# A change to a kernel

A Trainium2 kernel in raw Bass. Each change is traced through the code before it is run; then its result is given, and at the end why.

## The inputs

The reference program's inputs, by name, type and shape:

~~~text
x: float32 [8, 512, 512]
ctx_1024: float32 [8, 77, 512]
L0_xattn_Wq: float32 [512, 512]
L0_xattn_bq: float32 [512]
L0_xattn_Wk: float32 [512, 512]
L0_xattn_bk: float32 [512]
L0_xattn_Wv: float32 [512, 512]
L0_xattn_bv: float32 [512]
L0_xattn_Wo: float32 [512, 512]
L0_xattn_bo: float32 [512]
L0_ffn_ln1_weight: float32 [512]
L0_ffn_ln1_bias: float32 [512]
L0_ffn_ln2_weight: float32 [512]
L0_ffn_ln2_bias: float32 [512]
L0_ffn_qkv_weight: float32 [768, 512]
L0_ffn_proj_weight: float32 [512, 512]
L0_ffn_router_weight: float32 [512, 8]
L0_ffn_moe_w1: float32 [8, 512, 1024]
L0_ffn_moe_w2: float32 [8, 1024, 512]
~~~

## The kernel

This version passes the check below. Parts that the changes do not touch are left out, as marked.

~~~python
from contextlib import ExitStack
import concourse.bass as bass
from concourse import mybir
F32 = mybir.dt.float32
F32R = mybir.dt.float32r
I32 = mybir.dt.int32
F16 = mybir.dt.float16
ALU = mybir.AluOpType
ACT = mybir.ActivationFunctionType
X = mybir.AxisListType.X
P = 128
S = 8
L = 512
D = 512
KT = D // P
H = 16
DH = D // H
SK = 77
NKV = 4
HQ = H // NKV
QKV = D + 2 * NKV * DH
NC = L // P
NT = S * NC
N = S * L
E = 8
F = 1024
FT = F // P
CAP = 1280
BPE = CAP // P
NBLK = E * BPE
GB = 2
GPE = BPE // GB
NG = E * GPE
EPS = 1e-5
SCALE = float(DH) ** -0.5
MASKED = -2.0 ** 100
TB = 32
FX = 7
HUGE = -3e38
ZW = D + E
BATCH = 8
SMALL_WIDTHS = (("bk", KT), ("bq", KT), ("ln1w", KT), ("ln1b", KT), ("ln2w", KT), ("ln2b", KT), ("wr", KT * E),
                ("ident", P), ("mask", SK), ("blocks", 4))
SMALL_PLACES, SMALL = {}, 0
# ... lines 45 to 47 left out
CONST_WIDTHS = (("ranks", E), ("number", NT), ("ramp", P))
CONST_PLACES, CONSTS = {}, 0
# ... lines 50 to 52 left out
CROSS = 27456
class At:
    def __init__(self, c, off, period=8):
        self.c, self.off, self.period = c, off, period
        self.s = off % period
        self.chunk = c + off // period
    def count(self, k, i=0):
        if isinstance(self.c, int):
            return k * (self.period * self.c + self.off) + i
        return self.c * (k * self.period) + (k * self.off + i)
    def turns(self, ring, k=16, i=0):
        return (self.c * (k * (self.period // ring))) + (k * (self.off // ring) + i)
    def within(self, n):
        return not isinstance(self.c, int) or 0 <= self.period * self.c + self.off < n
def need(engine, sem, value):
    if not isinstance(value, int) or value > 0:
        engine.wait_ge(sem, value)
def need_apart(engine, *waits):
    waits = [(sem, v if isinstance(v, int) else engine.to_reg(v)) for sem, v in waits]
    if not all(isinstance(v, int) for _, v in waits):
        engine.wait_ge(waits[0][0], 1)
    for sem, v in waits:
        need(engine, sem, v)
def bc(ap, axis, shape):
    return ap.unsqueeze(axis).to_broadcast(shape)
def build(nc, a, out):
    x2d = a["x"].rearrange("b l d -> (b l) d")
    out2d = out.rearrange("b l d -> (b l) d")
    z2d = nc.dram_tensor("normed_tokens", [N, ZW], F32, kind="Internal").ap()
    mid = nc.dram_tensor("attended_rows", [N, D], F32, kind="Internal").ap()
    whole = ExitStack()
    with whole:
        def sem(name):
            return whole.enter_context(nc.semaphore(name))
        def keeper(stack):
            def sb(name, shape, dt=F32):
                return stack.enter_context(nc.sbuf_tensor(name, shape, dt))
            return sb
# ... lines 91 to 97 left out
        with lasting:
            weights = expert_weights(a, keeper(lasting), sem)
            xg = keeper(lasting)("xg", [P, 2, GB, ZW])
            rows = keeper(lasting)("rows", [P, NBLK], I32)
# ... lines 102 to 109 left out
        with main:
            build_main(nc, a, x2d, mid, out2d, z2d, small, logits, tops, choice, rows, weights, groups, keeper(main), sem)
        experts = ExitStack()
        with experts:
            build_experts(nc, out2d, z2d, small, rows, weights, groups, keeper(experts), sem)
LP = 4
FF = LP + 10
STEPS = NT + FF + 6
EARLY_LOW = FF
KEY_BANKS = (6, 7, 0, 1, 2, 3, 4, 5)
LATE = NT + LP + 2
FIRST_PIECES = {LATE: (0,), LATE + 2: (1,), LATE + 4: (2,), LATE + 6: (3,), LATE + 8: (4,), LATE + 9: (5,),
                LATE + 10: (6,), LATE + 11: (7,)}
CHOICES = ((STEPS - 6, 0, 27), (STEPS - 2, 27, 31), (STEPS, 31, 32))
COUNTS = {STEPS - 5: (0, 7, 1), STEPS - 4: (7, 15, 1), STEPS - 3: (15, 27, 1), STEPS - 1: (27, 31, 2)}
PASSES = ((0, 0), (0, 1), (1, 0))
def tile(i, lag):
    return i - lag if 0 <= i - lag < NT else None
def psum_jobs(i):
    tx, tq, tp, tw = tile(i, 1), tile(i, 2), tile(i, LP), tile(i, LP + 1)
    fz, fq, fs, fo, ft, fr = (tile(i, FF + n) for n in range(6))
    jobs = [("xt", tx, 0, 1)] + [("pt", tp, j, 0) for j in range(4)] + [("p2t", fo, 0, 0), ("zt", fz, 0, 0)]
    if i % 2 == 0:
        jobs += [("q", tq, 0, 0), ("q", tq, 1, 0)]
    jobs += [("wo", tw, 0, 0), ("s2", fs, 0, 1), ("o2", fo, 0, 1), ("s", tq, 0, 0), ("qkv", fq, 0, 1),
             ("lg", fr, 0, 1), ("qkv", fq, 1, 1)]
    if tq is not None and tq < S:
        jobs += [("val", tq, 0, 1)]
    jobs += [("z2t", ft, 0, 1), ("pv", tp, 0, 1), ("pj", fo, 0, 1)]
    return [job for job in jobs if job[1] is not None]
def own_bank(kind, t, j):
    if kind == "q":
        return j
    if kind in ("pt", "val"):
        return 4 + j % 2
    odd = {"xt": t, "pv": t + LP - 1, "wo": t + LP + 1}[kind] % 2
    return 6 + odd
def psum_plan():
    place, ousted, user, turn = {}, {}, [None] * 8, [0, 0]
    def take(job, banks):
        place[job] = banks[0]
        ousted[job] = [user[b] for b in banks if user[b] is not None]
        for b in banks:
            user[b] = job
# ... lines 154 to 168 left out
def build_main(nc, a, x2d, mid, out2d, z2d, small, logits, tops, choice, row_table, weights, groups, sb, sem):
# ... lines 170 to 195 left out
    def part(start, shape):
        size = 1
        for n in shape:
            size *= n
        names = "abcd"[:len(shape)]
        ap = shared_space[:, start:start + size]
        if len(shape) == 1:
            return ap
        return ap.rearrange(f"p ({' '.join(names)}) -> p {' '.join(names)}",
                            **{n: size_n for n, size_n in zip(names, shape)})
# ... lines 206 to 230 left out
    with main_psum:
        ps = main_psum.enter_context(nc.psum_tensor("main_ps", [P, 8, 512], F32))
        small_in, wv_in, wq_in, wo_in, qkv_in, pj_in, bias_in, tok_in = (
            sem(n) for n in ("small_in", "wv_in", "wq_in", "wo_in", "qkv_in", "pj_in", "bias_in", "tok_in"))
        keys_in = [sem(f"keys_in{k}") for k in range(KT)]
        xa_in = [sem(f"xa_in{n}") for n in range(3)]
        xc_in = [sem(f"xc_in{n}") for n in range(2)]
        fx_in = [sem(f"fx_in{n}") for n in range(FX)]
        x2_out = [sem(f"x2_out{n}") for n in range(2)]
        z2_out = [sem(f"z2_out{n}") for n in range(4)]
        base_out = [sem(f"base_out{n}") for n in range(FX)]
        names = ("tok_done key_mm key_done val_mm val_done wq_hi wq_lo wo_hi wo_lo piece_hi piece_lo "
                 "stat_x rstd_x normed_x xt_mm xt_hi xt_lo q_mm q_evac s_mm shifted exp_done rec_done shared pt_mm "
                 "pt_evac pv_mm o_hi o_lo wo_mm bias_x x2_done stat_f rstd_f shift_f z_done zt_mm y_done z_hi z_lo "
                 "qkv_mm q_turned k_turned v_kept v_spread s2_mm s2_sub exp2 rec2_done shared2 p2t_mm p2t_evac "
                 "o2_mm ao_done a_hi a_lo pj_mm h0_done h1_done stat_h rstd_h z2_done base_done z2t_mm y2_done "
                 "lg_mm lg_evac cleared dve_link pool_link "
                 "consts_done counted gap gap_exp weighed prefixed blks hots tabled xg_cleared").split()
        s = {n: sem(n) for n in names}
        const_in = sem("const_in")
        place, ousted = psum_plan()
        read_out = {
            "key": lambda t, j: (s["key_done"], t + 1), "val": lambda t, j: (s["val_done"], t + 1),
            "pt": lambda t, j: (s["pt_evac"], 4 * t + j + 1), "xt": lambda t, j: (s["xt_lo"], t + 1),
            "zt": lambda t, j: (s["y_done"], 4 * t + 4), "o2": lambda t, j: (s["ao_done"], t + 1),
            "q": lambda t, j: (s["q_evac"], 2 * t + 2 * j + 2), "s2": lambda t, j: (s["s2_sub"], t + 1),
# ... lines 257 to 262 left out
        def bank(kind, t, j=0):
            return ps[:, place[kind, t, j], :]
        def bank_free(pe, kind, t, j=0):
            for old, t_old, j_old in ousted[kind, t, j]:
                pe.wait_ge(*read_out[old](t_old, j_old))
        def row0(t):
            return (t % S) * L + (t // S) * P
        def block_rows(dram, f, j):
            first = (f // 8) * P + (f % 8) * 16 + 4 * j
            return dram.rearrange("(s l) d -> s l d", l=L)[:, first:first + 4, :]
        def link(engine, name, counter, instruction):
            counter[0] += 1
            instruction.then_inc(s[name], 1)
            engine.wait_ge(s[name], counter[0])
        def split_matmuls(pe, dst, lhs, rhs):
            for k in range(KT):
                for n, (l, r) in enumerate(PASSES):
                    last = pe.matmul(dst, lhs(l, k), rhs(r, k), start=k == 0 and n == 0,
                                     stop=k == KT - 1 and n == 2)
            return last
        def parts(ap):
            return ap.rearrange("p (k n) -> p k n", k=KT)
        def weight_piece(i):
            n = i - 3
            if not 0 <= n < 8:
                return None
            if n < 4:
                return n, rqkv[:, n, :], [w[:, n, :] for w in wqkv], qkv_in
            return n, rpj[:, n - 4, :], [w[:, n - 4, :] for w in wpj], pj_in
        def chosen(i):
            for n, (at, first_tile, end) in enumerate(CHOICES):
                if at == i:
                    return n, first_tile, end
            return None
        HC = S * SK // 2
        block = main_psum.enter_context(nc.Block())
        @block.sync
        def _(sp):
            def load_x(t):
                need(sp, s["xt_mm"], t - 2)
                sp.dma_start(xa[:, t % 3, :], x2d[row0(t):row0(t) + P, :]).then_inc(xa_in[t % 3], 16)
            for k in range(KT):
# ... lines 305 to 362 left out
        def _(pool):
            linked = [0]
            def power(dst, var, work):
                link(pool, "pool_link", linked, pool.tensor_scalar(work, var, EPS, None, ALU.add))
                return pool.tensor_tensor(dst, work, expo[:, 0:1], ALU.pow)
            def factors(i):
                f = tile(i, FF - 1)
                if f is not None:
                    pool.wait_ge(s["stat_f"], f + 1)
                    var = mvf[:, f % 2, 1:2]
                    pool.tensor_scalar(wf[:, 0:1], var, 1.0 + EPS, EPS * EPS, ALU.mult, ALU.add)
                    link(pool, "pool_link", linked, pool.tensor_scalar(wf[:, 1:2], var, EPS, None, ALU.add))
                    need(pool, s["h0_done"], f - 7)
                    pool.tensor_tensor(rf[:, f % 8, :], wf[:, :], expo[:, :], ALU.pow).then_inc(s["rstd_f"], 1)
                    pool.wait_ge(s["rstd_f"], f + 1)
                    pool.tensor_scalar(shift[:, f % 8:f % 8 + 1], mvf[:, f % 2, 0:1], rf[:, f % 8, 1:2], -1.0,
                                       ALU.mult, ALU.mult).then_inc(s["shift_f"], 1)
# ... lines 380 to 387 left out
            for i in range(STEPS):
# ... lines 389 to 396 left out
                if f is not None:
                    pool.wait_ge(s["stat_h"], f + 1)
                    power(rh[:, f % 2:f % 2 + 1], mvh[:, f % 2, 1:2], wh[:, :]).then_inc(s["rstd_h"], 1)
                    pool.tensor_tensor(fx[:, f % FX, :], fx[:, f % FX, :], h1[:, f % 4, 0:D], ALU.add)\
                        .then_inc(s["base_done"], 1)
                if i > LATE:
# ... lines 403 to 424 left out
                if t is not None:
                    pool.wait_ge(bias_in, 32)
                    pool.wait_ge(xc_in[t % 2], 16 * (t // 2 + 1))
                    pool.tensor_tensor(xc[:, t % 2, :], xc[:, t % 2, :], bo[:, :], ALU.add).then_inc(s["bias_x"], 1)
                t = tile(i, -1)
                if t is not None and t > 1:
# ... lines 431 to 443 left out
                if f is not None:
                    pool.wait_ge(s["gap_exp"], f + 1)
                    later = ex[:, f % 2:f % 2 + 1]
                    link(pool, "pool_link", linked, pool.tensor_scalar(share_sum[:, :], later, 1.0, None, ALU.add))
                    link(pool, "pool_link", linked,
                         pool.tensor_tensor(share[:, 0:1], share_sum[:, :], expo2[:, :], ALU.pow))
# ... lines 450 to 470 left out
        def _(act):
            def norm_x(t):
                act.wait_ge(s["rstd_x"], t + 1)
                act.activation(xa[:, t % 3, :], xa[:, t % 3, :], ACT.Identity, bias=shift_x[:, t % 2:t % 2 + 1],
                               scale=rx[:, t % 2:t % 2 + 1]).then_inc(s["normed_x"], 1)
# ... lines 476 to 479 left out
            def exponentials(i):
                t = tile(i, 2)
                if t is not None:
                    for half in range(2):
                        act.wait_ge(s["shifted"], 2 * t + half + 1)
                        shares = pr[:, t % 2, 2 * half:2 * half + 2, :, :]
                        act.activation(shares, shares, ACT.Exp, scale=SCALE).then_inc(s["exp_done"], 1)
            def high_halves(i):
                t = tile(i, LP)
                if t is not None:
                    act.wait_ge(s["pv_mm"], t + 1)
                    need(act, s["wo_mm"], t)
                    act.activation(oT[0][:, :, :], parts(bank("pv", t)), ACT.Copy).then_inc(s["o_hi"], 1)
# ... lines 493 to 496 left out
            for i in range(STEPS):
                t = tile(i, 1)
                if t is not None:
                    act.wait_ge(s["xt_mm"], t + 1)
                    need(act, s["q_mm"], 2 * (t // 2))
                    act.activation(xT[0][:, :, (t % 2) * P:(t % 2 + 1) * P], parts(bank("xt", t)), ACT.Copy)\
                        .then_inc(s["xt_hi"], 1)
                if i == 2:
                    act.wait_ge(tok_in, 32)
# ... lines 506 to 608 left out
        def _(dve):
            linked = [0]
            def chained(instruction):
                link(dve, "dve_link", linked, instruction)
            def stats(src, bn, mv):
                chained(dve.bn_stats(bn[:, :], src))
                return dve.bn_aggr(mv, bn[:, :])
            def stats_x(t):
                dve.wait_ge(xa_in[t % 3], 16 * (t // 3 + 1))
                need(dve, s["stat_x"], t)
                need(dve, s["rstd_x"], t - 1)
                stats(xa[:, t % 3, :], bnx, mvx[:, t % 2, :]).then_inc(s["stat_x"], 1)
# ... lines 621 to 623 left out
            def choose(n, a, b):
# ... lines 625 to 628 left out
                for k in range(2):
# ... lines 630 to 634 left out
                    if k == 0:
                        chained(dve.scalar_tensor_tensor(rest[:, a:b, :], hot[:, 0, a:b, :], HUGE, src, ALU.mult,
                                                         ALU.add))
                dve.tensor_tensor(choice["both"][:, a:b, :], hot[:, 0, a:b, :], hot[:, 1, a:b, :], ALU.add)\
                   .then_inc(s["counted"], 1)
            def last_tile(t):
                for k in range(2):
                    src = (rest if k else logits)[:, t, :]
                    chained(dve.scalar_tensor_tensor(equal[:, 0, :], src, tops[:, t, k:k + 1], ranks, ALU.is_equal,
                                                     ALU.mult))
                    chained(dve.tensor_reduce(first[:, k, t:t + 1], equal[:, 0, :], X, ALU.max))
                    chained(dve.tensor_scalar(hot[:, k, t, :], ranks, first[:, k, t:t + 1], None, ALU.is_equal))
                    if k == 0:
                        chained(dve.scalar_tensor_tensor(rest[:, t, :], hot[:, 0, t, :], HUGE, src, ALU.mult, ALU.add))
                dve.tensor_tensor(choice["both"][:, t, :], hot[:, 0, t, :], hot[:, 1, t, :], ALU.add)\
                   .then_inc(s["counted"], 1)
            def find_slots():
# ... lines 652 to 654 left out
                places = ps[:, place["place", 0, 0], 0:NT * E].rearrange("p (t e) -> p t e", e=E)
                chained(dve.tensor_scalar(base, first, -float(BPE), float(E * BPE), ALU.mult, ALU.add))
                dve.wait_ge(s["prefixed"], 1)
                chained(dve.tensor_tensor(product, hot, bc(places, 1, [P, 2, NT, E]), ALU.mult))
                chained(dve.tensor_reduce(within, product, X, ALU.add))
                dve.tensor_scalar(over, within, float(CAP), 1000.0, ALU.is_ge, ALU.mult)
                chained(dve.tensor_copy(wi, within))
                chained(dve.tensor_scalar(ri, wi, P - 1, None, ALU.bitwise_and))
                dve.tensor_tensor(base, base, over, ALU.add)
                chained(dve.tensor_copy(row, ri))
                dve.tensor_copy(choice["row16"], ri)
                chained(dve.tensor_tensor(block_start, within, row, ALU.subtract))
                chained(dve.scalar_tensor_tensor(blk, block_start, 1.0 / P, base, ALU.mult, ALU.add))
            def one_hots():
                row, blk, ramps, number = (choice[c] for c in ("row16", "blk", "ramps", "number"))
# ... lines 670 to 682 left out
            def write_rows():
                table = ps[:, place["table", 0, 0], 0:NBLK]
                empty, negative, token = (choice[c] for c in ("empty", "negative", "token"))
                dve.wait_ge(s["tabled"], 2 * NT // BATCH)
                dve.tensor_scalar(negative, table, 0.0, N / 2.0 - 1, ALU.is_lt, ALU.add)
                chained(dve.tensor_scalar(empty, table, 0.0, 2.0 * N - (N / 2.0 - 1), ALU.is_equal, ALU.mult))
                chained(dve.tensor_tensor(token, table, empty, ALU.add))
                chained(dve.tensor_tensor(token, token, negative, ALU.add))
                chained(dve.tensor_copy(row_table[:, :], token))
            for t in range(2):
# ... lines 693 to 696 left out
            def take_keys(first, end):
                for n in range(first, end):
                    m, h = divmod(n, 2)
                    dve.wait_ge(s["key_mm"], n + 1)
                    dve.tensor_scalar(kT[:, m, h * HC:(h + 1) * HC], bank("key", n)[:, 0:HC], bk[:, m:m + 1], None,
                                      ALU.add).then_inc(s["key_done"], 1)
            def low_halves(i):
                t = tile(i, LP + 1)
                if t is not None:
                    dve.wait_ge(s["o_hi"], t + 1)
                    dve.tensor_tensor(oT[1][:, :, :], parts(bank("pv", t)), oT[0][:, :, :].bitcast(F32),
                                      ALU.subtract).then_inc(s["o_lo"], 1)
                t = tile(i, 1)
                if t is not None:
                    dve.wait_ge(s["xt_hi"], t + 1)
                    half = slice((t % 2) * P, (t % 2 + 1) * P)
                    dve.tensor_tensor(xT[1][:, :, half], parts(bank("xt", t)), xT[0][:, :, half].bitcast(F32),
                                      ALU.subtract).then_inc(s["xt_lo"], 1)
            take_keys(0, 6)
            def stats_f(i):
                f = tile(i, FF - 1)
                if f is not None:
                    dve.wait_ge(fx_in[f % FX], 64 * (f // FX + 1))
                    need(dve, s["shift_f"], f - 1)
                    stats(fx[:, f % FX, :], bnf, mvf[:, f % 2, :]).then_inc(s["stat_f"], 1)
            for i in range(STEPS):
# ... lines 723 to 730 left out
                if f is not None:
                    dve.wait_ge(s["h0_done"], f + 1)
                    dve.wait_ge(s["pj_mm"], f + 1)
                    dve.tensor_tensor(h1[:, f % 4, 0:D], bank("pj", f), h1[:, f % 4, 0:D], ALU.add)\
                       .then_inc(s["h1_done"], 1)
                    dve.wait_ge(s["h1_done"], f + 1)
# ... lines 737 to 741 left out
                if t is not None:
# ... lines 743 to 745 left out
                    need(dve, x2_out[t % 2], 16 * (t // 2))
                    dve.tensor_tensor(x2[:, t % 2, :], bank("wo", t), xc[:, t % 2, :], ALU.add)\
                       .then_inc(s["x2_done"], 1)
                if i > LATE:
                    stats_f(i)
                f = tile(i, FF + 2)
                if f is not None:
# ... lines 753 to 755 left out
                    chained(dve.tensor_reduce(nm2[:, :], scores, X, ALU.max, negate=True))
                    dve.tensor_tensor(p2, scores, bc(nm2[:, :], 2, [P, 16, TB]), ALU.add).then_inc(s["s2_sub"], 1)
                f = tile(i, FF + 3)
                if f is not None:
# ... lines 760 to 763 left out
                if t is not None:
# ... lines 765 to 767 left out
                    if t < S:
                        m = mask.unsqueeze(1).unsqueeze(1).to_broadcast([P, 4, 4, SK])
                        chained(dve.tensor_tensor(scores, scores, m, ALU.add))
                    chained(dve.tensor_reduce(nm[:, :].rearrange("p (b g) -> p b g", b=4), scores, X, ALU.max,
                                              negate=True))
# ... lines 773 to 777 left out
                if t is not None:
                    need(dve, s["pt_mm"], 4 * (t - 1))
                    for half in range(2):
                        dve.tensor_tensor(pr[:, t % 2, 2 * half:2 * half + 2, :, :],
                                          scores[:, 2 * half:2 * half + 2, :, :],
                                          bc(nm[:, 8 * half:8 * half + 8].rearrange("p (b g) -> p b g", b=2), 3,
                                             [P, 2, 4, SK]), ALU.add).then_inc(s["shifted"], 1)
                f = tile(i, FF + 4)
                if f is not None:
# ... lines 787 to 791 left out
                if f is not None:
                    dve.wait_ge(s["exp2"], f + 1)
                    need(dve, s["shared2"], f - 1)
                    chained(dve.tensor_reduce(den2[:, :], p2, X, ALU.add))
                    dve.reciprocal(rec2[:, f % 2, :], den2[:, :]).then_inc(s["rec2_done"], 1)
                t = tile(i, 2)
                if t is not None and t < S:
                    dve.wait_ge(s["val_mm"], t + 1)
                    dve.wait_ge(bias_in, 32)
                    dve.tensor_tensor(va[:, t, :, :], bank("val", t)[0:SK, :].rearrange("p (h d) -> p h d", h=H),
                                      bv.rearrange("p (h d) -> p h d", h=H), ALU.add).then_inc(s["val_done"], 1)
                f = tile(i, FF + 1)
                if f is not None:
# ... lines 805 to 828 left out
                if t is not None:
                    need(dve, s["shared"], 2 * (t - 1))
                    for half in range(2):
                        heads = slice(8 * half, 8 * half + 8)
                        dve.wait_ge(s["exp_done"], 2 * t + half + 1)
                        shares = pr[:, t % 2, 2 * half:2 * half + 2, :, :].rearrange("p b g k -> p (b g) k")
                        chained(dve.tensor_reduce(den[:, heads], shares, X, ALU.add))
                        dve.reciprocal(rec[:, t % 2, heads], den[:, heads]).then_inc(s["rec_done"], 1)
                f = tile(i, FF - 1)
# ... lines 838 to 848 left out
        def _(pe):
            def transposes(kind, t, src):
                bank_free(pe, kind, t)
                for k in range(KT):
                    last = pe.transpose(bank(kind, t)[:, k * P:(k + 1) * P], src[:, k * P:(k + 1) * P], ident)
                return last
# ... lines 855 to 877 left out
            for i in range(STEPS):
                tx, tq, tp, tw = tile(i, 1), tile(i, 2), tile(i, LP), tile(i, LP + 1)
                fz, fq, fs, fo, ft, fr = (tile(i, FF + n) for n in range(6))
                if tx is not None:
                    pe.wait_ge(s["normed_x"], tx + 1)
                    transposes("xt", tx, xa[:, tx % 3, :]).then_inc(s["xt_mm"], 1)
                if tp is not None:
                    for b in range(4):
# ... lines 886 to 897 left out
                if i % 2 == 0 and tq is not None:
                    pe.wait_ge(s["xt_lo"], tq + 2)
                    pe.wait_ge(s["wq_lo"], 1)
                    for j in range(2):
# ... lines 902 to 925 left out
                    pe.wait_ge(s["v_spread"], fo + 1)
                    bank_free(pe, "o2", fo)
                    for g in range(NKV):
                        last = pe.matmul(bank("o2", fo)[:, g * P:(g + 1) * P], p2T[:, g, :],
                                         vbd[:, g, :, :].rearrange("p j d -> p (j d)"), start=True, stop=True)
                    last.then_inc(s["o2_mm"], 1)
                if tq is not None:
                    pe.wait_ge(s["q_evac"], 4 * (tq // 2) + 4)
                    pe.wait_ge(s["key_done"], 8)
                    bank_free(pe, "s", tq)
                    for g in range(4):
                        for b in range(4):
                            rows = slice(b * DH, (b + 1) * DH)
                            last = pe.matmul(ps[:, b, g * SK:(g + 1) * SK],
                                             qT[rows, g, (tq % 2) * P:(tq % 2 + 1) * P],
                                             kT[rows, g, (tq % S) * SK:(tq % S + 1) * SK], start=True, stop=True)
                    last.then_inc(s["s_mm"], 1)
                if fq is not None:
                    pe.wait_ge(s["piece_lo"], 8)
                    pe.wait_ge(s["z_lo"], fq + 1)
                    bank_free(pe, "qkv", fq, 0)
                if fr is not None:
                    pe.wait_ge(s["y2_done"], 4 * fr + 4)
                    bank_free(pe, "lg", fr)
                for k in range(KT):
                    if fq is not None:
                        for n, (l, r) in enumerate(PASSES):
                            last = pe.matmul(bank("qkv", fq, 0), zT[fq % 2][l][:, k, :], wqkv[r][:, k, 0:D],
                                             start=k == 0 and n == 0, stop=k == KT - 1 and n == 2)
                        if k == KT - 1:
                            last.then_inc(s["qkv_mm"], 1)
                    if fr is not None:
                        last = pe.matmul(bank("lg", fr)[:, 0:E], y2[:, k, :], wr[:, k, :], start=k == 0,
                                         stop=k == KT - 1)
                        if k == KT - 1:
                            last.then_inc(s["lg_mm"], 1)
                if fq is not None:
                    bank_free(pe, "qkv", fq, 1)
                    split_matmuls(pe, bank("qkv", fq, 1)[:, 0:QKV - D], lambda h, k: zT[fq % 2][h][:, k, :],
                                  lambda h, k: wqkv[h][:, k, D:QKV]).then_inc(s["qkv_mm"], 1)
                if tq is not None and tq < S:
                    pe.wait_ge(wv_in, 16)
                    bank_free(pe, "val", tq)
                    for k in range(KT):
                        last = pe.matmul(bank("val", tq)[0:SK, :], cT[:, k, tq * SK:(tq + 1) * SK], rv[:, k, :],
                                         start=k == 0, stop=k == KT - 1)
                    last.then_inc(s["val_mm"], 1)
                if ft is not None:
                    pe.wait_ge(s["z2_done"], ft + 1)
                    transposes("z2t", ft, h1[:, ft % 4, 0:D]).then_inc(s["z2t_mm"], 1)
                if tp is not None:
                    pe.wait_ge(s["pt_evac"], 4 * tp + 4)
                    need(pe, s["val_done"], min(tp + 1, S))
                    bank_free(pe, "pv", tp)
                    for g in range(4):
                        for b in range(4):
                            last = pe.matmul(bank("pv", tp)[b * DH:(b + 1) * DH, g * P:(g + 1) * P],
                                             va[:, tp % S, 4 * g + b, :], pT[:, b, g, :], start=True, stop=True)
                    last.then_inc(s["pv_mm"], 1)
                if fo is not None:
                    pe.wait_ge(s["a_lo"], fo + 1)
                    bank_free(pe, "pj", fo)
                    split_matmuls(pe, bank("pj", fo), lambda h, k: aT[h][:, k, :], lambda h, k: wpj[h][:, k, :])\
                        .then_inc(s["pj_mm"], 1)
                if i in COUNTS:
                    count_places(*COUNTS[i])
            count_places(NT - 1, NT, len(CHOICES)).then_inc(s["prefixed"], 1)
            for old, t_old, j_old in ousted["table", 0, 0]:
                pe.wait_ge(*read_out[old](t_old, j_old))
            for b in range(2 * NT // BATCH):
                pe.wait_ge(s["hots"], b + 1)
                for n in range(BATCH):
                    last = pe.matmul(ps[:, place["table", 0, 0], 0:NBLK], choice["hot_row"][:, b % 2, :, n],
                                     choice["hot_blk"][:, b % 2, :, n], start=b == 0 and n == 0,
                                     stop=b == 2 * NT // BATCH - 1 and n == BATCH - 1)
                last.then_inc(s["tabled"], 1)
def routing_buffers(sb):
    buffers = {"consts": sb("consts", [P, CONSTS]), "orders": sb("orders", [P, 3 * P], F16),
               "ramps": sb("ramps", [P, P, BATCH], F16), "number": sb("number16", [P, NT], F16),
               "row16": sb("row16", [P, 2, NT], F16), "blk": sb("blk", [P, 2, NT], F16), "both": sb("both", [P, NT, E], F16),
               "hot_row": sb("hot_row", [P, 2, P, BATCH], F16),
               "is_blk": sb("is_blk", [P, 2, NBLK, BATCH], F16), "hot_blk": sb("hot_blk", [P, 2, NBLK, BATCH], F16),
               "equal": sb("equal", [P, NT, E]), "hot": sb("hot", [P, 2, NT, E]), "rest": sb("rest", [P, NT, E]),
               "product": sb("product", [P, 2 * NT * E]), "empty": sb("empty", [P, NBLK]),
               "negative": sb("negative", [P, NBLK]), "token": sb("token", [P, NBLK])}
    for name in ("first", "within", "row", "over", "base", "block_start"):
        buffers[name] = sb(name, [P, 2, NT])
    for name in ("wi", "ri"):
        buffers[name] = sb(name, [P, 2, NT], I32)
    return {name: buffer[tuple(slice(None) for _ in buffer.shape)] for name, buffer in buffers.items()}
CH = 8
PER = 2 * GPE
TURN = (2, 3, 1, 4, 0)
def table_col(g, b):
    e, turn = divmod(g.s, GPE)
    at = At(g.c, g.off - turn + TURN[turn], PER)
    return at.count(GB, b)
def expert_weights(a, sb, sem):
    w1 = [[sb(f"w1_0{h}", [P, KT, F], F32R) for h in range(2)]]
    w2 = [[sb(f"w2_0{h}", [P, FT, D], F32R) for h in range(2)]]
    raw = sb("raw", [P, 2, F])
    raw_in = [sem(f"raw_in{i}") for i in range(2)]
    s = {n: sem("e_" + n) for n in ("w_hi", "w_lo", "fc1_mm", "fc2_mm")}
    def weight_piece(p, half, j):
        if j < 4:
            return w1[p][half][:, j, :]
        return w2[p][half][:, 2 * (j - 4):2 * (j - 4) + 2, :].rearrange("p f n -> p (f n)")
    def weights_free(engine, c, p, j):
        if isinstance(c, int) and c == 0:
            return
        last = At(c, GPE * p - GPE - 1, PER)
        if j < 4:
            engine.wait_ge(s["fc1_mm"], last.count(4, 4))
        else:
            engine.wait_ge(s["fc2_mm"], last.count(GB, GB))
    def load(sp, e, c, p, j):
        n = At(c, CH * p + j, 2 * CH)
        need(sp, s["w_lo"], n.count(1, -1))
        if j < 4:
            sp.dma_start(raw[:, j % 2, :], a["L0_ffn_moe_w1"].rearrange("e (k p) f -> (e k) p f", p=P)
                         [bass.ds(e * KT + j, 1), :, :].rearrange("a p f -> (a p) f"))\
              .then_inc(raw_in[j % 2], 16)
        else:
            src = a["L0_ffn_moe_w2"].rearrange("e (q f p) n -> (e q) p f n", f=2, p=P)
            sp.dma_start(raw[:, j % 2, :].rearrange("p (f n) -> p f n", f=2),
                         src[bass.ds(e * 4 + (j - 4), 1), :, :, :].rearrange("a p f n -> (a p) f n"))\
              .then_inc(raw_in[j % 2], 16)
    def high(act, c, p, j):
        n = At(c, CH * p + j, 2 * CH)
        act.wait_ge(raw_in[j % 2], At(c, (CH * p + j) // 2, CH).count(16, 16))
        weights_free(act, c, p, j)
        act.activation(weight_piece(p, 0, j), raw[:, j % 2, :], ACT.Copy).then_inc(s["w_hi"], 1)
    def low(pool, c, p, j):
        n = At(c, CH * p + j, 2 * CH)
        pool.wait_ge(s["w_hi"], n.count(1, 1))
        weights_free(pool, c, p, j)
        pool.tensor_tensor(weight_piece(p, 1, j), raw[:, j % 2, :],
                           weight_piece(p, 0, j).bitcast(F32), ALU.subtract).then_inc(s["w_lo"], 1)
    return {"w1": w1, "w2": w2, "load": load, "high": high, "low": low, "counts": s}
def build_experts(nc, out2d, z2d, small, rows_table, weights, groups, sb, sem):
    ident, ln2w, ln2b = small["ident"], small["ln2w"], small["ln2b"]
    w1, w2, load, high, low = (weights[n] for n in ("w1", "w2", "load", "high", "low"))
    sb("first_expert", [P, CROSS])
    w1.append([sb(f"w1_1{h}", [P, KT, F], F32R) for h in range(2)])
    w2.append([sb(f"w2_1{h}", [P, FT, D], F32R) for h in range(2)])
    xg, yk, gl, og = (groups[n] for n in ("xg", "yk", "gl", "og"))
    xT = [[sb(f"gT_{p}{h}", [P, KT, GB * P], F32R) for h in range(2)] for p in range(2)]
    hT = [groups["hT"], [sb(f"hT_1{h}", [P, FT, GB * P], F32R) for h in range(2)]]
    idx = sb("idx", [P, PER, GB], I32)
    kept = sb("kept", [P, PER, GB])
    W = GB * P
    with ExitStack() as st:
        pT = st.enter_context(nc.psum_tensor("gather_ps", [P, GB, 512], F32))
        pH = st.enter_context(nc.psum_tensor("hidden_ps", [P, 4, 512], F32))
        pY = st.enter_context(nc.psum_tensor("expert_ps", [P, GB, 512], F32))
        names = ("copied scattered xt_mm share_kept yk_done xt_hi xt_lo gelu h_lo "
                 "summed").split()
        s = {**weights["counts"], **{n: sem("e_" + n) for n in names}}
        gathered = [[sem(f"e_gathered{i}_{k}") for k in range(GB)] for i in range(2)]
        block = st.enter_context(nc.Block())
        def pipeline(engine, step):
            for i in range(PER):
                step(0, i)
            with engine.Fori(1, NG // PER) as c:
                for i in range(PER):
                    step(c, i)
            for i in range(PER):
                step(NG // PER, i)
        def expert_column(g):
            if isinstance(g.chunk, int):
                return slice(D + 2 * g.chunk + g.s // GPE, D + 2 * g.chunk + g.s // GPE + 1)
            return bass.ds(g.chunk * 2 + (D + g.s // GPE), 1)
        @block.sync
        def _(sp):
            for j in range(CH):
                load(sp, 1, 0, 1, j)
            with sp.Fori(1, E // 2) as c:
                for p in range(2):
                    for j in range(CH):
                        load(sp, c * 2 + p, c, p, j)
        def weights_free(engine, c, p, j):
            if isinstance(c, int) and c == 0:
                return
            last = At(c, GPE * p - GPE - 1, PER)
            if j < 4:
                engine.wait_ge(s["fc1_mm"], last.count(4, 4))
            else:
                engine.wait_ge(s["fc2_mm"], last.count(GB, GB))
        def split_pieces(c, i):
            p, g = divmod(i, GPE)
            if isinstance(c, int) and (c == E // 2 or (c == 0 and p == 0)):
                return []
            at = (0, 2, 4, 6, 7, 8)
            return [(c, p, j) for j in range(at[g], at[g + 1])]
        @block.gpsimd
        def _(pool):
            def rows(g, k):
                return bass.IndirectOffsetOnAxis(ap=idx[:, g.s, k:k + 1], axis=0)
            def step(c, i):
                g = At(c, i - 3, PER)
                if g.within(NG):
                    pool.tensor_copy(idx[:, g.s, :], rows_table[:, bass.ds(table_col(g, 0), GB)])\
                        .then_inc(s["copied"], 1)
                    need_apart(pool, (s["copied"], g.count(1, 1)), (s["share_kept"], g.count(1, -1)))
                    for k in range(GB):
                        pool.indirect_dma_start(out=xg[:, g.s % 2, k, :], out_offset=None, in_=z2d[:, :],
                                                in_offset=rows(g, k), bounds_check=N - 1,
                                                oob_is_err=False).then_inc(gathered[g.s % 2][k], 16)
                for piece in split_pieces(c, i):
                    low(pool, *piece)
                g = At(c, i - 7, PER)
                if g.within(NG):
                    need_apart(pool, (s["summed"], g.count(GB, GB)))
                    for k in range(GB):
                        pool.indirect_dma_start(out=out2d[:, :], out_offset=rows(g, k), in_=og[:, k, :],
                                                in_offset=None, bounds_check=N - 1, oob_is_err=False,
                                                compute_op=ALU.add).then_inc(s["scattered"], 16)
            pipeline(pool, step)
            pool.wait_ge(s["scattered"], 32 * NG)
        @block.scalar
        def _(act):
            def step(c, i):
                g = At(c, i - 6, PER)
                if g.within(NG):
                    for q in range(4):
                        act.wait_ge(s["fc1_mm"], g.count(4, q + 1))
                        need(act, s["h_lo"], g.count(4, q - 1))
                        act.activation(gl[:, q % 2, :], pH[:, q, :], ACT.Gelu_apprx_tanh)
                        need(act, s["fc2_mm"], g.count(GB, -GB))
                        act.activation(hT[g.s % 2][0][:, 2 * q:2 * q + 2, :].rearrange("p f n -> p (f n)"), pH[:, q, :],
                                       ACT.Gelu_apprx_tanh).then_inc(s["gelu"], 1)
                g = At(c, i - 4, PER)
                if g.within(NG):
                    for k in range(KT):
                        act.wait_ge(s["yk_done"], g.count(KT, k + 1))
                        need(act, s["fc1_mm"], g.count(4, -4))
                        act.activation(xT[g.s % 2][0][:, k, :], yk[:, k % 2, :], ACT.Copy).then_inc(s["xt_hi"], 1)
                for piece in split_pieces(c, i):
                    high(act, *piece)
            pipeline(act, step)
        @block.vector
        def _(dve):
            def step(c, i):
                g = At(c, i - 6, PER)
                if g.within(NG):
                    par = g.s % 2
                    for q in range(4):
                        dve.wait_ge(s["gelu"], g.count(4, q + 1))
                        need(dve, s["fc2_mm"], g.count(GB, -GB))
                        o = [hT[par][h][:, 2 * q:2 * q + 2, :].rearrange("p f n -> p (f n)") for h in range(2)]
                        dve.tensor_tensor(o[1], gl[:, q % 2, :], o[0].bitcast(F32), ALU.subtract)\
                           .then_inc(s["h_lo"], 1)
                g = At(c, i - 4, PER)
                if g.within(NG):
                    dve.wait_ge(s["xt_mm"], g.count(1, 1))
                    dve.tensor_scalar(kept[:, g.s, :], xg[:, g.s % 2, :, expert_column(g)], 1.0, None, ALU.mult)\
                       .then_inc(s["share_kept"], 1)
                    for k in range(KT + 1):
                        if k < KT:
                            need(dve, s["xt_lo"], g.count(KT, k - 1))
                            dve.tensor_scalar(yk[:, k % 2, :].rearrange("p (b n) -> p b n", b=GB),
                                              pT[:, :, k * P:(k + 1) * P], ln2w[:, k:k + 1], ln2b[:, k:k + 1],
                                              ALU.mult, ALU.add).then_inc(s["yk_done"], 1)
                        if k > 0:
                            dve.wait_ge(s["xt_hi"], g.count(KT, k))
                            dve.tensor_tensor(xT[g.s % 2][1][:, k - 1, :], yk[:, (k - 1) % 2, :],
                                              xT[g.s % 2][0][:, k - 1, :].bitcast(F32), ALU.subtract).then_inc(s["xt_lo"], 1)
                g = At(c, i - 7, PER)
                if g.within(NG):
                    for k in range(GB):
                        dve.wait_ge(s["fc2_mm"], g.count(GB, k + 1))
                        need(dve, s["scattered"], g.count(32))
                        dve.wait_ge(s["share_kept"], g.count(1, 1))
                        dve.tensor_scalar(og[:, k, :], pY[:, k, :], kept[:, g.s, k:k + 1], None, ALU.mult)\
                           .then_inc(s["summed"], 1)
            dve.memset(pH[:, :, :], 0.0)
            dve.memset(pY[:, :, :], 0.0)
            pipeline(dve, step)
        @block.tensor
        def _(pe):
            def first_row(g):
                return pe.value_load(rows_table[0:1, bass.ds(table_col(g, 0), 1)], min_val=0, max_val=2 * N)
            def step(c, i):
                g = At(c, i - 6, PER)
                if g.within(NG):
                    row = first_row(g)
                    p = g.s // GPE
                    if g.s % GPE == 0:
                        pe.wait_ge(s["w_lo"], c * (2 * CH) + (CH * (g.off // GPE) + 4))
                    pe.wait_ge(s["xt_lo"], g.count(KT, KT))
                    with pe.If(row < N):
                        for q in range(4):
                            need(pe, s["gelu"], g.count(4, q - 3))
                            for f in range(2):
                                cols = slice((2 * q + f) * P, (2 * q + f + 1) * P)
                                for k in range(KT):
                                    for n, (l, r) in enumerate(PASSES):
                                        last = pe.matmul(pH[:, q, f * W:(f + 1) * W], w1[p][l][:, k, cols],
                                                         xT[g.s % 2][r][:, k, :], start=k == 0 and n == 0,
                                                         stop=k == KT - 1 and n == 2)
                            last.then_inc(s["fc1_mm"], 1)
                    with pe.Else():
                        need(pe, s["gelu"], g.count(4))
                        pe.sem_inc(s["fc1_mm"], 4)
                g = At(c, i - 4, PER)
                if g.within(NG):
                    need(pe, s["yk_done"], g.count(KT))
                    for k in range(GB):
                        pe.wait_ge(gathered[g.s % 2][k], g.turns(2, 16, 16))
                        for m in range(KT):
                            last = pe.transpose(pT[:, k, m * P:(m + 1) * P], xg[:, g.s % 2, k, m * P:(m + 1) * P],
                                                ident[:, :])
                    last.then_inc(s["xt_mm"], 1)
                g = At(c, i - 7, PER)
                if g.within(NG):
                    row = first_row(g)
                    p = g.s // GPE
                    par = g.s % 2
                    if g.s % GPE == 0:
                        pe.wait_ge(s["w_lo"], c * (2 * CH) + (CH * (g.off // GPE) + CH))
                    pe.wait_ge(s["h_lo"], g.count(4, 4))
                    with pe.If(row < N):
                        for k in range(GB):
                            need(pe, s["summed"], g.count(GB, k - 1))
                            for f in range(FT):
                                for n, (l, r) in enumerate(PASSES):
                                    last = pe.matmul(pY[:, k, :], hT[par][l][:, f, k * P:(k + 1) * P],
                                                     w2[p][r][:, f, :], start=f == 0 and n == 0,
                                                     stop=f == FT - 1 and n == 2)
                            last.then_inc(s["fc2_mm"], 1)
                    with pe.Else():
                        need(pe, s["summed"], g.count(GB))
                        pe.sem_inc(s["fc2_mm"], GB)
            pipeline(pe, step)
NAMES = ["x", "L0_xattn_bv", "L0_xattn_bo", "L0_ffn_moe_w1", "L0_ffn_moe_w2"]
COLUMNS = {"bk": "L0_xattn_bk", "bq": "L0_xattn_bq", "ln1w": "L0_ffn_ln1_weight", "ln1b": "L0_ffn_ln1_bias",
           "ln2w": "L0_ffn_ln2_weight", "ln2b": "L0_ffn_ln2_bias"}
ROWS = {"wq_rows": "L0_xattn_Wq", "wk_rows": "L0_xattn_Wk", "wv_rows": "L0_xattn_Wv", "wo_rows": "L0_xattn_Wo"}
def constants(np):
    f32 = np.float32
    p = np.arange(P)
    seq, pos, block = p % TB // 4, p % 4, p // TB
    allowed = (pos[:TB, None] == pos[None, :TB]) & (seq[None, :TB] <= seq[:TB, None])
    place = block * 4 + pos
    number = seq[:, None] * L + place[:, None] + np.arange(NT)[None, :] * 16 - N // 2
    number = number + (number >= 0)
    return {
        "ident": np.eye(P, dtype=f32),
        "mask": np.where(p[:, None] >= np.arange(SK)[None, :], 0.0, MASKED).astype(f32),
        "blocks": (block[:, None] == np.arange(4)[None, :]).astype(f32),
        "token_sel": np.tile(np.eye(TB, dtype=f32), (1, 4)),
        "token_mask": np.tile(np.where(allowed, 0.0, MASKED).astype(f32), (1, 16)),
        "routing_orders": np.concatenate(
            [((seq[:, None] == seq[None, :]) & (place[:, None] < place[None, :])), seq[:, None] == seq[None, :],
             seq[:, None] < seq[None, :]], axis=1).astype(f32),
        "routing_consts": np.concatenate(
            [np.tile(E - np.arange(E), (P, 1)), number,
             np.tile(np.arange(P), (P, 1))], axis=1).astype(f32),
    }
def kernel(**inputs):
    import numpy as np
    import concourse.bacc as bacc
    from concourse.bass_utils import run_bass_kernel_spmd
    def rows(w):
        return w.reshape(KT, P, -1).transpose(1, 0, 2)
    nc = bacc.Bacc("TRN2", target_bir_lowering=False, num_devices=1)
    laid = {name: inputs[name] for name in NAMES}
    tables = constants(np)
    pieces = {name: np.asarray(inputs[of]).reshape(KT, P).T for name, of in COLUMNS.items()}
    pieces["wr"] = rows(np.asarray(inputs["L0_ffn_router_weight"])).reshape(P, KT * E)
    pieces.update({name: tables.pop(name) for name in ("ident", "mask", "blocks")})
    laid["small"] = np.concatenate([pieces[name] for name, _ in SMALL_WIDTHS], axis=1)
    laid.update({name: rows(np.asarray(inputs[of])) for name, of in ROWS.items()})
    laid["ctx_columns"] = rows(np.asarray(inputs["ctx_1024"]).reshape(S * SK, D).T)
    groups = np.asarray(inputs["L0_ffn_qkv_weight"]).reshape(NKV, HQ + 2, DH, D)
    laid["qkv_rows"] = rows(np.concatenate([groups[:, :HQ].reshape(D, D), groups[:, HQ].reshape(P, D),
                                            groups[:, HQ + 1].reshape(P, D)]).T)
    laid["proj_rows"] = rows(np.asarray(inputs["L0_ffn_proj_weight"]).T)
    laid.update(tables)
    arrays, aps = {}, {}
    for name, v in laid.items():
        v = np.ascontiguousarray(v)
        arrays[name + "_dram"] = v
        aps[name] = nc.dram_tensor(name + "_dram", v.shape, mybir.dt.from_np(v.dtype), kind="ExternalInput").ap()
    out = nc.dram_tensor("out_dram", (S, L, D), F32, kind="ExternalOutput").ap()
    build(nc, aps, out)
    result = run_bass_kernel_spmd(nc, [arrays], core_ids=[0])
    return result.results[0]["out_dram"]
~~~

## The check

Each version is built for the chip and then run in the instruction-level simulator with its race detector on. The run must end, and the outputs must be finite and agree with the reference within bounds. A version can fail by a data race, a semaphore race, a deadlock, NaN or inf, wrong values, a read of memory that it has not written, or a refusal by the build. The simulator fills memory that was never written with NaN and refuses most reads of bytes that still belong to an earlier tile.

## Change 1, to the kernel above

~~~diff
--- before.py
+++ after.py
@@ -1078,9 +1078,10 @@
         pT = st.enter_context(nc.psum_tensor("gather_ps", [P, GB, 512], F32))
         pH = st.enter_context(nc.psum_tensor("hidden_ps", [P, 4, 512], F32))
         pY = st.enter_context(nc.psum_tensor("expert_ps", [P, GB, 512], F32))
-        names = ("copied scattered xt_mm share_kept yk_done xt_hi xt_lo gelu h_lo "
+        names = ("copied xt_mm share_kept yk_done xt_hi xt_lo gelu h_lo "
                  "summed").split()
         s = {**weights["counts"], **{n: sem("e_" + n) for n in names}}
+        scattered = [sem(f"e_scattered{k}") for k in range(GB)]
         gathered = [[sem(f"e_gathered{i}_{k}") for k in range(GB)] for i in range(2)]
         block = st.enter_context(nc.Block())
         def pipeline(engine, step):
@@ -1135,13 +1136,14 @@
                     low(pool, *piece)
                 g = At(c, i - 7, PER)
                 if g.within(NG):
-                    need_apart(pool, (s["summed"], g.count(GB, GB)))
                     for k in range(GB):
+                        need_apart(pool, (s["summed"], g.count(GB, k + 1)))
                         pool.indirect_dma_start(out=out2d[:, :], out_offset=rows(g, k), in_=og[:, k, :],
                                                 in_offset=None, bounds_check=N - 1, oob_is_err=False,
-                                                compute_op=ALU.add).then_inc(s["scattered"], 16)
+                                                compute_op=ALU.add).then_inc(scattered[k], 16)
             pipeline(pool, step)
-            pool.wait_ge(s["scattered"], 32 * NG)
+            for k in range(GB):
+                pool.wait_ge(scattered[k], 16 * NG)
         @block.scalar
         def _(act):
             def step(c, i):
@@ -1194,7 +1196,7 @@
                 if g.within(NG):
                     for k in range(GB):
                         dve.wait_ge(s["fc2_mm"], g.count(GB, k + 1))
-                        need(dve, s["scattered"], g.count(32))
+                        need(dve, scattered[k], g.count(16))
                         dve.wait_ge(s["share_kept"], g.count(1, 1))
                         dve.tensor_scalar(og[:, k, :], pY[:, k, :], kept[:, g.s, k:k + 1], None, ALU.mult)\
                            .then_inc(s["summed"], 1)
~~~

### Trace

1. Hunks, in order.
 - Names: `scattered` leaves the name list; a list `scattered[k]`, k = 0..1, is created (`e_scattered0`, `e_scattered1`).
 - Pool: the wait `(s["summed"], g.count(GB, GB))` moves inside the k loop with `k + 1`; each scatter-add increments `scattered[k]`; the final wait is 16 * NG on each.
 - Vector: the wait before writing `og[:, k, :]` becomes `scattered[k]` at `g.count(16)`.

2. Names. Does any printed line still read the removed `s["scattered"]`? The scatter, the final wait and the vector wait were its users, and all three are replaced. The semaphore total rises by one. Main holds about 118 and experts 21, plus those in left-out lines, against 256 in the Trainium skill's overview.

3. Counts. NG = 8 * 5 = 40, PER = 10. At g = 0 the pool waits `summed` >= 1, scatters k = 0, waits >= 2, scatters k = 1; the vector engine waits `g.count(16)` = 0, skipped by `need`. At c = 1, i = 0, g = 3: `count(GB, 1)` = 20 - 14 + 1 = 7, the seventh increment, and `count(16)` = 160 - 112 = 48, three scatters on that semaphore. At g = 39: waits 79 and 80 on `summed`, 624 on `scattered[k]`, and the final 16 * 40 = 640 equals 40 increments of 16.

4. Can a wait be met by the wrong increments? `summed` has one incrementer, the vector engine, in order k = 0 then 1. Scatter (g, k) is issued after `summed` 2g+k+1, whose write waited `scattered[k]` >= 16g. So at most one DMA per `scattered[k]` is in flight, which fits the skill's DMA page on one semaphore per in-flight slot. The older form had two in flight but waited for the full 32. No semaphore race.

5. `og`. Vector writes `og[:, 0, :]` of g after scatter (g-1, 0) completed, and `og[:, 1, :]` after (g-1, 1). While pool's DMA reads half 0, vector writes half 1: disjoint bytes. Closed by `need(dve, scattered[k], g.count(16))`.

6. `idx`. Slot g.s is rewritten for g+10 at step g+13. By then the pool has passed `summed` 2(g+5)+2, and both vector writes of g+5 followed `scattered[0]` and `scattered[1]` >= 16(g+5), so both scatters of g have finished with their offsets. Closed.

7. Deadlock? Pool waits for less at k = 0 than before, and vector's k = 1 write needs only `fc2_mm`, `share_kept` and an earlier scatter. PE waits on `summed` and never on a scatter; its Else branch still waits `g.count(GB)`. No cycle.

8. `need_apart` in a loop trip turns the value into a register twice per step, then waits `summed` >= 1 and the value. By c = 1 the semaphore is at least 6, so the extra wait is harmless. Each register is dead after its wait; ten more short-lived ones.

9. DRAM. Which scatter-adds may now overlap? Formerly vector waited 32g before k = 0, so group g followed all of g-1. Now (g, 0) follows only (g-1, 0); (g-1, 1) may still be in flight. The skill's DMA page warns that an accumulate beside another access of the same bytes loses writes. Do they share rows? Inside one expert a token appears once, so rows are distinct; (g, 0) with (g, 1) was already concurrent on that ground. Empty slots hold values beyond N - 1 and are dropped.

10. The expert border: g-1 is turn 4, `TURN[4]` = 0, so k = 1 is block 1 of expert e, slots 128..255. Group g is turn 0, `TURN[0]` = 2, so k = 0 is block 4 of e+1, slots 512..639. `routing_orders` (same sequence and earlier place, same sequence, earlier sequence) suggests that slots follow token order; `count_places` is left out. With about 1024 tokens per expert, block 1 covers roughly tokens 512..1023 and block 4 tokens 2048..2559. Sharing a row would need loads skewed about twofold or more near those positions, while the capacity is 1280. A shared row is therefore possible only with strong skew.

11. Could further groups overlap? (g+1, 0) is issued behind (g, 1), which required (g-1, 1) complete, so only neighbours overlap. That bounds step 9.

12. Weighing. Counts, `og`, `idx` and progress close. The riskiest new access is the scatter-add of (g, 0) beside (g-1, 1) into `out2d`; it rests on row disjointness, given by one expert's unique tokens and at the border by `TURN = (2, 3, 1, 4, 0)`. A data race there is the remaining risk if the rows did meet or the detector took whole ranges, though the two scatters of one group already overlap as whole ranges. A pass is forecast.

Verdict before the run: it passes the check (chance of passing: 77 in 100).

### Result

The version failed with a data race.

~~~text
RaceCondition: Single-core race (core 0)
READ(out_dram) without proper synchronization with prior op WRITE(out_dram) that updates e_scattered1 to 160, but this READ only waited on e_scattered1 >= 144. Both are SDMA packets (numbered per (queue, engine) ring, over the whole run, in the order their producers registered them): prior is packet #47 on SWDGE queue 0 (qPoolDynamic) engine 0; current is packet #50 on SWDGE queue 0 (qPoolDynamic) engine 2: different SDMA engines of one queue, and nothing but a waited semaphore orders packets across engines. Remedy: wait the earlier DMA's semaphore before issuing the later one, or keep every p [cut]
Prior Instruction I-14170 :  PL DMACopy out=[dt.float32@out_dram_set:[[512, 4096], [1, 512]]] in=[dt.float32@og_set+512:[[1024, 128], [1, 512]], dt.int32@idx_set+19:[[20, 128], [1, 1]], R[Pool_val_4095_14168]] queue=qPoolDynamic mode=Copy oob_is_err=False cce_op=AluOpType.add single_packet=False ant_dge_precooked=False  update:S[e_scattered1]+=16
Current Instruction I-14203 :  PL DMACopy out=[dt.float32@out_dram_set:[[512, 4096], [1, 512]]] in=[dt.float32@og_set:[[1024, 128], [1, 512]], dt.int32@idx_set:[[20, 128], [1, 1]], R[Pool_val_4095_14201]] queue=qPoolDynamic mode=Copy oob_is_err=False cce_op=AluOpType.add single_packet=False ant_dge_precooked=False  update:S[e_scattered0]+=16
~~~

## Trying a fix

The prior DMA takes e_scattered1 to 160, its tenth increment, and reads idx_set+19: group 9, k = 1. The current one reads idx_set and og half 0: group 10, k = 0. The 144 is the wait before group 9 wrote half 1. The new vector wait asks group 10's half 0 only for scattered[0] >= 160; formerly 32 * 10 covered both scatters. Group 9 ends expert 1 and group 10 starts expert 2, so a token may have a slot in both; step 10 discounted such a shared row. Engines 0 and 2 are unordered. The remedy text is cut. Pool must wait scattered[1] >= 16g before a border's k = 0 scatter, at every border. Inside an expert tokens are distinct; waiting in Pool leaves the vector halves apart.

~~~diff
--- before.py
+++ after.py
@@ -1138,5 +1138,8 @@
                 if g.within(NG):
                     for k in range(GB):
-                        need_apart(pool, (s["summed"], g.count(GB, k + 1)))
+                        waits = [(s["summed"], g.count(GB, k + 1))]
+                        if k == 0 and g.s % GPE == 0:
+                            waits.append((scattered[1], g.count(16)))
+                        need_apart(pool, *waits)
                         pool.indirect_dma_start(out=out2d[:, :], out_offset=rows(g, k), in_=og[:, k, :],
                                                 in_offset=None, bounds_check=N - 1, oob_is_err=False,
~~~

At group 10 Pool now waits scattered[1] >= 160 before issuing k = 0, and likewise at 5, 15 and up to 35; group 0 gives zero and is skipped. Only already issued DMAs are awaited, so no cycle arises, and the next increment is issued after the wait. One more short-lived register appears at loop borders. The remaining risk is an overlap inside one expert, which distinct tokens should exclude; groups 1 to 4 raised nothing. Chance of passing: 87 in 100.

The patched version passed the check.

The run confirms that ordering each border's k = 0 scatter behind all of the group before removes the reported race; the patched version was not run on a chip. It cures the fault at the seven borders and leaves neighbours inside an expert free to overlap. That the rows inside an expert are distinct rests on `count_places`, whose lines are left out. It gives up the overlap of those border scatters. The vector's k = 0 write could carry the same wait, but would then hold back its half of `og`.

## Why change 1 failed

The deciding rule is in the Trainium skill's DMA page: being issued on the same queue is not a substitute for a wait on the earlier DMA's completion semaphore when the packets may lie on different engines, and an accumulate reads its destination before writing it. Before the change `need(dve, s["scattered"], g.count(32))` protected these rows. On a chip an expert's contribution could be lost whenever a row is shared and the adds overlap (not run).

The trace in hindsight. Step 9 found the unordered pair, (g, 0) beside (g-1, 1), and step 10 the expert border. Step 10 then went wrong: "Sharing a row would need loads skewed about twofold or more near those positions". It assumed about 1024 tokens per expert and evenly spread slots, and turned blocks into token ranges while admitting that `count_places` is left out. No printed line guarantees such balance.

Step 12 made this worse by saying that disjointness was "given" at the border by `TURN = (2, 3, 1, 4, 0)`. That tuple only permutes groups inside an expert. The printed `choice["both"]` adds two hot vectors per token, so a row may belong to two experts, and the old wait for 32g was the only order at the border.

The counts in steps 3, 4, 6 and 11 hold. The trace named no second fault, and the patched version showed none.

To carry over. When one completion semaphore for accumulating scatters is split per buffer half, check that each scatter still waits for every earlier scatter that may name the same destination rows, especially where the expert changes. An expected spread of the data does not replace that wait.
